# A change to a kernel

A Trainium2 kernel in Tile for eight cores. Each change is traced through the code before it is run; then its result is given, and at the end why.

## The inputs

From the reference program:

~~~python
kernel_name = 'mk_vit_tower_d1_tok_img4096_r4_a9e5e8'
~~~

The reference program's inputs, by name, type and shape, before any split over the cores:

~~~text
x: bfloat16 [32, 64, 64, 2]
L0_tok_A_abslog: bfloat16 [64, 64]
L0_tok_A_phase: bfloat16 [64, 64]
L0_attn_Wq: bfloat16 [1024, 4096]
L0_attn_Wk: bfloat16 [1024, 1024]
L0_attn_Wv: bfloat16 [1024, 1024]
L0_attn_Wo: bfloat16 [4096, 1024]
L0_ffn_gate_w: bfloat16 [8, 1024]
L0_ffn_base_w: bfloat16 [1024, 1024]
L0_ffn_base_b: bfloat16 [1024]
L0_ffn_lora_A: bfloat16 [8, 16, 1024]
L0_ffn_lora_B: bfloat16 [8, 1024, 16]
~~~

## The kernel

This version passes the check below.

~~~python
import math
import ml_dtypes
import numpy as np
from concourse import mybir
from concourse.kernels.custom_comms.mesh import tile_mesh_alltoall_device
from concourse.kernels.custom_comms.operand import get_peer_info
from concourse.libnrt import PhysicalAddress, logical_to_physical_core_id
BF = mybir.dt.bfloat16
F32 = mybir.dt.float32
ALU = mybir.AluOpType
ACT = mybir.ActivationFunctionType
AX = mybir.AxisListType
GROUP = [list(range(8))]
CORES = ("core_a", "core_b", "hbm")
TWO_PI = 2.0 * math.pi
ROUND = 1.5 * 2.0**23
GCLAMP = 80.0
def input_shard_spec():
    return {
        "x": (None, CORES, None, None),
        "L0_tok_A_abslog": (CORES, None),
        "L0_tok_A_phase": (CORES, None),
    }
def _tables():
    p = np.arange(128)
    t = p % 64
    c = {}
    c["ident"] = np.eye(128)
    same = (p[:, None] // 64) == (p[None, :] // 64)
    tri = (t[:, None] <= t[None, :]).astype(np.float64) - (t[:, None] <= 31)
    c["tri"] = np.where(same, tri, 0.0)
    half = np.arange(64)
    inv = 1.0 / 10000.0 ** (2.0 * half / 128)
    fr = t[:, None] * inv[None, :]
    cos, sin = np.cos(fr), np.sin(fr)
    c["cosk"] = np.concatenate([cos, cos], 1)
    c["sink"] = np.concatenate([-sin, sin], 1)
    s = 1.0 / math.sqrt(128.0)
    c["cosq"] = c["cosk"] * s
    c["sinq"] = c["sink"] * s
    col = np.arange(64)
    valid = col[None, :] <= t[:, None]
    c["madd"] = np.tile(np.where(valid, 0.0, -1e30), (1, 4))
    c["m01"] = np.where(valid, 1.0, 0.0)
    c["ones"] = np.full((128, 128), 1.0 / 1024)
    names = ["ident", "tri", "cosk", "sink", "cosq", "sinq", "madd", "m01", "ones"]
    pos, at = {}, 0
    for n in names:
        pos[n] = (at, at + c[n].shape[1])
        at += c[n].shape[1]
    bf = np.concatenate([c[n] for n in names], 1).astype(ml_dtypes.bfloat16)
    main, fine = np.arange(128.0), 128.0 * np.arange(8)
    bm = np.zeros((8, 1152))
    for h in range(8):
        bm[h, 128 * h : 128 * h + 128] = main
        bm[h, 1024 + 16 * h : 1040 + 16 * h] = np.concatenate([fine, fine])
    bp = np.zeros((26, 1152))
    left = bm / TWO_PI
    for k in range(3):
        bp[8 * k : 8 * k + 8] = left.astype(ml_dtypes.bfloat16).astype(np.float64)
        left = left - bp[8 * k : 8 * k + 8]
    quarter = np.tile(np.repeat([0.25, 0.5], 8), 8)
    bp[24] = np.concatenate([np.full(1024, 0.25), quarter])
    bp[25] = np.concatenate([np.zeros(1024), quarter + 0.25])
    half = np.zeros((2, 128))
    half[0, 0:64] = half[1, 64:128] = 1.0
    return bf, pos, *(a.astype(ml_dtypes.bfloat16) for a in (half, bm, bp))
def kernel(tc, ins, outs):
    nc = tc.nc
    out = outs[0]
    bf_np, pos, half_np, bm_np, bp_np = _tables()
    cb_d = nc.inline_tensor(bf_np, name="cb_table")
    bm_d = nc.inline_tensor(bm_np, name="bm_table")
    bp_d = nc.inline_tensor(bp_np, name="bp_table")
    half_d = nc.inline_tensor(half_np, name="half_table")
    x_d, al_d, ph_d = ins["x"], ins["L0_tok_A_abslog"], ins["L0_tok_A_phase"]
    wq_d, wk_d, wv_d, wo_d = (ins["L0_attn_W" + n] for n in "qkvo")
    gw_d, bw_d, bb_d = ins["L0_ffn_gate_w"], ins["L0_ffn_base_w"], ins["L0_ffn_base_b"]
    la_d, lb_d = ins["L0_ffn_lora_A"], ins["L0_ffn_lora_B"]
    V, S, G, T = nc.vector, nc.scalar, nc.gpsimd, nc.tensor
    def after(inst, *earlier):
        for e in earlier:
            tc.add_manual_dep(
                inst.ins,
                e.ins.name,
                mybir.DependencyInfo(mybir.DependencyClass.NoSync, mybir.DependencyReason.DATA),
                reason="engine order",
            )
        return inst
    with tc.sbuf_pool(name="main", bufs=1) as mp, tc.psum_pool(name="ps", bufs=1) as pp:
        def bank(tag, bufs=1, dt=F32):
            return pp.tile([128, 512 if dt == F32 else 1024], dt, tag=tag, bufs=bufs, name=tag)
        mm_ps = lambda name="mm": bank("mm", 2)
        tr_ps = lambda name="tr": bank("tr", 1, BF)
        sa_ps = lambda name="sa": bank("sa")
        pt_ps = lambda name="pt": bank("pt")
        ot_ps = lambda name="ot": bank("ot")
        ac_ps = lambda name="ac": bank("ac", 2)
        NLE = "natural_log_exp_and_others"
        ring = tc.sbuf_pool(name="ring", bufs=5)
        wp = ring.__enter__()
        tokp = tc.sbuf_pool(name="tokp", bufs=1)
        kp = tokp.__enter__()
        NID = 128
        cb = mp.tile([128, bf_np.shape[1]], BF, name="cb")
        alm = kp.tile([8, 2, 64], BF, name="alm")
        alp = kp.tile([26, 2, 64], BF, name="alp")
        bm = kp.tile([8, 1152], BF, name="bm")
        bp = kp.tile([26, 1152], BF, name="bp")
        xs = kp.tile([128, 2, 128], BF, name="xs")
        for k in range(3):
            nc.sync.dma_start(out=alp[8 * k : 8 * k + 8], in_=ph_d[:, :].unsqueeze(1).broadcast_to([8, 2, 64]))
        nc.scalar.dma_start(out=bp[:], in_=bp_d[:, :])
        nc.scalar.dma_start(out=alp[24:26].rearrange("h d n -> h (d n)"), in_=half_d[:, :])
        nc.sync.dma_start(out=alm[:], in_=al_d[:, :].unsqueeze(1).broadcast_to([8, 2, 64]))
        nc.scalar.dma_start(out=bm[:], in_=bm_d[:, :])
        idt = mp.tile([128, 128], BF, name="idt")
        nc.scalar.dma_start(out=idt[:], in_=cb_d[:, 0:NID])
        S.preload_act_table_set(NLE)
        nc.sync.dma_start(
            out=xs[:], in_=x_d[:, :, :, :].rearrange("(a c) h n r -> (c h) a (n r)", a=2)
        )
        cst = {n: cb[:, a:b] for n, (a, b) in pos.items()}
        ident = idt[:]
        if True:
            def wchunk(src, gate=None, pool=None, tag="w"):
                w = (pool or wp).tile([128, 4096], BF, tag=tag, name=tag)
                v = w[:].rearrange("p (a n) -> p a n", a=src.shape[1])
                if gate is not None:
                    G.tensor_copy(w[0:1, 0:1], gate)
                nc.sync.dma_start(out=v, in_=src)
                return v
            rows = lambda d, n: d[n * 512 : (n + 1) * 512, :].rearrange("(k p) n -> p k n", p=128)
            cols = lambda d, n: d[:, n * 512 : (n + 1) * 512].rearrange("(k p) n -> p k n", p=128)
            bw = [wchunk(rows(bw_d, n)) for n in range(2)]
            nc.sync.dma_start(out=cb[:], in_=cb_d[:, :])
            la = mp.tile([128, 1024], BF, name="la")
            nc.sync.dma_start(out=la[:], in_=la_d[:, :, :].rearrange("e r d -> (e r) d"))
            gw = mp.tile([8, 1024], BF, name="gw")
            nc.sync.dma_start(out=gw[:], in_=gw_d[:, :])
            lb = kp.tile([128, 8, 8, 16], BF, name="lb")
            nc.sync.dma_start(out=lb[:], in_=lb_d[:, :, :].rearrange("e (p k) r -> p e k r", k=8))
            bias = mp.tile([1, 1024], BF, name="bias")
            nc.sync.dma_start(out=bias[:], in_=bb_d[:].unsqueeze(0))
            wk = [wchunk(cols(wk_d, 0))]
            lbk = mp.tile([128, 8, 8, 16], BF, name="lbk")
            G.tensor_copy(lbk[:].rearrange("p k e r -> p e k r"), lb[:])
            aps = ot_ps("aps")
            def outer(w, c0, c1, ps):
                a, t = ((alm, bm), (alp, bp))[w]
                T.matmul(ps, lhsT=a[:].rearrange("h d n -> h (d n)"), rhs=t[:, c0:c1], start=True, stop=True)
                return ps
            for w, a in enumerate((alm, alp)):
                T.matmul(
                    aps[:, 8 * w : 8 * w + 8],
                    lhsT=a[0:8].rearrange("h d n -> h (d n)"),
                    rhs=ident[0:8, 0:8],
                    start=True,
                    stop=True,
                )
            angj_ps, magj_ps = (outer(w, 1024, 1152, aps[:, 128 + 128 * w : 256 + 128 * w]) for w in (1, 0))
            ang_ps = [outer(1, 512 * i, 512 * i + 512, mm_ps()[:]) for i in range(2)]
            mag_ps = [outer(0, 512 * i, 512 * i + 512, ac_ps()[:]) for i in range(2)]
            ang = kp.tile([128, 2, 512], F32, name="ang")
            mag = kp.tile([128, 2, 512], F32, name="mag")
            tab = kp.tile([128, 8, 128], BF, name="tab")
            fj = kp.tile([128, 3, 128], F32, name="fj")
            tv = tab[:].rearrange("p (i h) k -> p i (h k)", i=2)
            sm = kp.tile([128, 12, 2, 8], F32, name="sm")
            apt = kp.tile([128, 2, 8], F32, name="apt")
            s3 = lambda k: sm[:, k]
            def frac(y, r):
                V.tensor_scalar(r, y, ROUND, ROUND, op0=ALU.add, op1=ALU.subtract)
                return V.tensor_tensor(r, y, r, op=ALU.subtract)
            V.tensor_copy(apt[:], aps[:, 0:16].rearrange("p (w h) -> p w h", w=2))
            eA = kp.tile([128, 8], F32, name="eA")
            exps = [S.activation(fj[:, 2], magj_ps, ACT.Exp), S.activation(eA[:], apt[:, 0], ACT.Exp)]
            for i in range(2):
                exps.append(S.activation(mag[:, i], mag_ps[i], ACT.Exp))
            V.tensor_scalar(s3(1)[:, 0], apt[:, 1], 1.0 / TWO_PI, 0.25, op0=ALU.mult, op1=ALU.add)
            V.tensor_scalar(s3(1)[:, 1], apt[:, 1], 1.0 / TWO_PI, None, op0=ALU.mult)
            frac(s3(1), s3(0))
            frac(angj_ps, fj[:, 1])
            sins = [after(S.activation(fj[:, 1], fj[:, 1], ACT.Sin, scale=TWO_PI), *exps)]
            sins.append(after(S.activation(s3(2), s3(0), ACT.Sin, scale=TWO_PI), *exps))
            for i in range(2):
                frac(ang_ps[i], ang[:, i])
                sins.append(after(S.activation(ang[:, i], ang[:, i], ACT.Sin, scale=TWO_PI), *exps))
                G.tensor_tensor(tv[:, i], mag[:, i], ang[:, i], op=ALU.mult)
            nle = after(S.preload_act_table_set(NLE), *sins)
            V.tensor_scalar(s3(3)[:, 1], s3(0)[:, 1], TWO_PI, None, op0=ALU.mult)
            V.tensor_copy(s3(3)[:, 0], apt[:, 0])
            V.tensor_tensor(s3(4), s3(3), s3(3), op=ALU.mult)
            V.tensor_tensor(s3(5)[:, 0], s3(4)[:, 0], s3(4)[:, 1], op=ALU.add)
            V.reciprocal(s3(5)[:, 1], s3(5)[:, 0])
            V.scalar_tensor_tensor(
                s3(6), s3(3), 2.0, s3(5)[:, 1].unsqueeze(1).broadcast_to([128, 2, 8]), op0=ALU.mult, op1=ALU.mult
            )
            b2 = lambda ap: ap.unsqueeze(1).broadcast_to([128, 2, 8])
            V.tensor_tensor(s3(7), s3(2), b2(eA[:]), op=ALU.mult)
            V.tensor_scalar(s3(7)[:, 0], s3(7)[:, 0], -1.0, None, op0=ALU.add)
            V.tensor_tensor(s3(8), s3(7), b2(s3(6)[:, 0]), op=ALU.mult)
            V.tensor_tensor(s3(9), s3(7), b2(s3(6)[:, 1]), op=ALU.mult)
            V.tensor_tensor(s3(10)[:, 0], s3(8)[:, 0], s3(9)[:, 1], op=ALU.add)
            V.tensor_tensor(s3(10)[:, 1], s3(8)[:, 1], s3(9)[:, 0], op=ALU.subtract)
            xd = kp.tile([128, 2, 2, 2, 64], BF, name="xd")
            for r in range(2):
                src = xs[:].rearrange("p a (n r) -> p a r n", r=2)[:, :, r, :]
                G.tensor_copy(xd[:, r], src.unsqueeze(2).broadcast_to([128, 2, 2, 64]))
            cr = bank("pt")
            for r in range(2):
                for a in range(2):
                    k = (2 * r + a) * 128
                    T.matmul(
                        cr[:, k : k + 128],
                        lhsT=xd[:, r, a].rearrange("p d n -> p (d n)"),
                        rhs=ident,
                        start=True,
                        stop=True,
                    )
            crs = kp.tile([128, 2, 8, 32], BF, name="crs")
            for r in range(2):
                after(S.copy(crs[:, r], cr[:, 256 * r : 256 * r + 256].rearrange("p (c h) -> p h c", h=8)), sins[1])
            pq = kp.tile([128, 3, 8, 2, 8], F32, name="pq")
            pab = kp.tile([128, 2, 8, 8], BF, name="pab")
            w1 = kp.tile([128, 8, 8, 32], BF, name="w1")
            w2 = kp.tile([128, 8, 8, 32], BF, name="w2")
            send = kp.tile([128, 8, 256], BF, name="send")
            sv = send[:].rearrange("p s (h j c) -> p h j s c", h=8, j=8)
            V.tensor_tensor(pq[:, 2].rearrange("p h w j -> p (h w j)"), fj[:, 1], fj[:, 2], op=ALU.mult)
            t2 = pq[:, 2].rearrange("p h w j -> p h (w j)")
            for k in range(2):
                V.tensor_tensor(
                    pq[:, k].rearrange("p h w j -> p h (w j)"),
                    t2,
                    s3(10)[:, k].unsqueeze(2).broadcast_to([128, 8, 16]),
                    op=ALU.mult,
                )
            V.tensor_tensor(pab[:, 0], pq[:, 0, :, 0], pq[:, 1, :, 1], op=ALU.add)
            V.tensor_tensor(pab[:, 1], pq[:, 0, :, 1], pq[:, 1, :, 0], op=ALU.subtract)
            for h0, h1, k, eng in ((0, 4, 0, V), (0, 4, 1, V), (4, 6, 1, G), (4, 6, 0, V), (6, 8, 1, G), (6, 8, 0, V)):
                n = h1 - h0
                eng.tensor_tensor(
                    (w1, w2)[k][:, h0:h1],
                    crs[:, k, h0:h1].unsqueeze(2).broadcast_to([128, n, 8, 32]),
                    pab[:, k, h0:h1].unsqueeze(3).broadcast_to([128, n, 8, 32]),
                    op=ALU.mult,
                )
            for q in range(4):
                hp = (mm_ps, mm_ps, ot_ps, sa_ps)[q]()
                for k in range(2):
                    h = 2 * q + k
                    o = hp[:, 256 * k : 256 * k + 256]
                    for i, w in enumerate((w1, w2)):
                        last = T.matmul(o, lhsT=tab[:, h], rhs=w[:, h].rearrange("p j c -> p (j c)"), start=i == 0, stop=i == 1)
                    i4 = o.rearrange("p (j s c) -> p j s c", j=8, s=8)
                    (S.copy if q < 2 else V.tensor_copy)(sv[:, h], i4)
            rec = mp.tile([128, 8, 256], BF, name="rec")
            def keep_warm(src, n):
                ps = bank("pt")
                for _ in range(n):
                    T.matmul(ps[:, 0:256], lhsT=ident, rhs=src, start=True, stop=True)
            keep_warm(send[:, 0], 8)
            tile_mesh_alltoall_device(tc, rec[:], send[:], replica_groups=GROUP)
            rv = rec[:].rearrange("p r (h j c) -> p (r h) j c", h=8, j=8)
            rj = rec[:].rearrange("p r (h j c) -> p j (r h) c", h=8, j=8)
            stat = sa_ps("stat")
            mu = stat[:, 0:256].rearrange("p (h c) -> p h c", c=4)
            sq = mp.tile([128, 2, 8, 128], BF, name="sq")
            hT = mp.tile([128, 8, 4, 64], BF, name="hT")
            hc = mp.tile([128, 8, 4, 64], BF, name="hc")
            rstd = mp.tile([128, 2], F32, name="rstd")
            epst = mp.tile([128, 1], F32, name="epst")
            V.memset(epst[:], 1e-5)
            for j in range(8):
                mean = T.matmul(mu, lhsT=cst["ones"], rhs=rj[:, j], start=j == 0, stop=j == 7)
            var = ot_ps("var")
            for tt in range(2):
                cs = slice(2 * tt, 2 * tt + 2)
                for j in range(0, 8, 4):
                    V.tensor_tensor(
                        hc[:, j : j + 4, cs, :].rearrange("p j c h -> p j h c"),
                        rj[:, j : j + 4, :, cs],
                        mu[:, :, cs].unsqueeze(1).broadcast_to([128, 4, 64, 2]),
                        op=ALU.subtract,
                    )
                S.square(sq[:, tt], hc[:, :, cs, :].rearrange("p j c h -> p j (c h)"))
            def variance(tt):
                v = var[:, tt : tt + 1]
                for j in range(8):
                    T.matmul(v, lhsT=sq[:, tt, j, :], rhs=cst["ones"][:, 0:1], start=j == 0, stop=j == 7)
                after(S.activation(rstd[:, tt : tt + 1], v, ACT.Ln, bias=epst[:]), nle)
                S.activation(rstd[:, tt : tt + 1], rstd[:, tt : tt + 1], ACT.Exp, scale=-0.5)
            wt_ps = lambda: pp.tile([128, 1024], BF, tag="ac", bufs=2, name="wt")
            baseT = mp.tile([128, 8, 1024], BF, name="baseT")
            for i in range(2):
                for j in range(0, 8, 2):
                    t = wt_ps()
                    for k in range(2):
                        for o in range(4):
                            turn = T.transpose(
                                t[:, (4 * k + o) * 128 : (4 * k + o) * 128 + 128],
                                bw[i][:, o, (j + k) * 128 : (j + k) * 128 + 128],
                                ident,
                            )
                            if 4 * i + j // 2 > 1:
                                after(turn, last if 4 * i + j // 2 < 5 else mean)
                    S.copy(baseT[:, j : j + 2, 512 * i : 512 * i + 512], t[:].rearrange("p (j o) -> p j o", j=2))
            xl = lambda j, tt: hc[:, j, 2 * tt : 2 * tt + 2, :].rearrange("p c h -> p (c h)")
            gate = rec[0:1, 0, 0:1]
            one = mp.tile([1, 128], BF, name="one")
            V.memset(one[:], 1.0)
            wv = [wchunk(cols(wv_d, 0), gate)]
            wqs = [wchunk(cols(wq_d, g), gate) for g in range(2)]
            wk.append(wchunk(cols(wk_d, 1), gate))
            for j in range(8):
                G.tensor_copy(hT[:, j].rearrange("p c h -> p h c"), rj[:, j])
            tokp.__exit__(None, None, None)
            wop = tc.sbuf_pool(name="wop", bufs=1, reuse_waits="tile")
            wo_pool = wop.__enter__()
            workp = tc.sbuf_pool(name="workp", bufs=1, reuse_waits="tile")
            kw = workp.__enter__()
            def proj(ps, w, tt):
                for j in range(8):
                    T.matmul(ps[:], lhsT=xl(j, tt), rhs=w[:, j, :], start=j == 0, stop=j == 7)
            def bc(ap, n):
                return ap.unsqueeze(1).broadcast_to([128, n, 128])
            def rope(dst, src, cos, sin, tmp, eng):
                V.tensor_tensor(dst, src, bc(cos, 4), op=ALU.mult)
                V.tensor_tensor(
                    tmp.rearrange("p h (w d) -> p h w d", w=2),
                    src.rearrange("p h (w d) -> p h w d", w=2)[:, :, ::-1, :],
                    sin.rearrange("p (w d) -> p w d", w=2).unsqueeze(1).broadcast_to([128, 4, 2, 64]),
                    op=ALU.mult,
                )
                eng.tensor_tensor(dst, dst, tmp, op=ALU.add)
            def work(shape, dt, name, bufs=2):
                return kw.tile(shape, dt, tag=name, bufs=bufs, name=name)
            Vn = mp.tile([128, 2, 1024], BF, name="Vn")
            kT = mp.tile([128, 8, 2, 2, 128], BF, name="kT")
            eG = mp.tile([128, 2, 1024], BF, name="eG")
            b4 = lambda ap, n: ap.unsqueeze(2).broadcast_to([128, 4, n])
            def scaled(ps, tt):
                qb = work([128, 4, 128], BF, "qb", 4)
                S.mul(qb[:].rearrange("p h d -> p (h d)"), ps[:], rstd[:, tt : tt + 1])
                return qb
            def feature_softmax(qb):
                nm = work([128, 4], F32, "nm", 4)
                Z = work([128, 4], F32, "Z", 4)
                rZ = work([128, 4], F32, "rZ", 4)
                E = work([128, 4, 128], BF, "E", 3)
                V.tensor_reduce(nm[:], qb[:], axis=AX.X, op=ALU.max, negate=True)
                for h in range(4):
                    S.activation(E[:, h, :], qb[:, h, :], ACT.Exp, bias=nm[:, h : h + 1], accum_out=Z[:, h : h + 1])
                V.reciprocal(rZ[:], Z[:])
                G.tensor_tensor(E[:], E[:], b4(rZ[:], 128), op=ALU.mult)
                return E
            def keys(n, tr):
                kbs = []
                for tt in range(2):
                    ps = mm_ps("kps")
                    proj(ps, wk[n], tt)
                    if n == 0:
                        variance(tt)
                    kbs.append(scaled(ps, tt))
                values(n)
                for tt, kb in enumerate(kbs):
                    E = feature_softmax(kb)
                    kb2 = kb[:].rearrange("p h d -> p (h d)")
                    kf = work([128, 512], F32, "kf", 1)
                    na = work([128, 512], BF, "na", 1)
                    V.scalar_tensor_tensor(na[:], kb2, -1.0, kb2, op0=ALU.mult, op1=ALU.max)
                    S.activation(kf[:], na[:], ACT.Exp, scale=-1.0)
                    S.activation(kf[:], kf[:], ACT.Ln, bias=1.0)
                    gg = work([128, 512], BF, "gg", 1)
                    V.scalar_tensor_tensor(gg[:], kb2, 0.0, kf[:], op0=ALU.min, op1=ALU.subtract)
                    gp = sa_ps("gp")
                    T.matmul(gp[:], lhsT=cst["tri"], rhs=gg[:], start=True, stop=True)
                    gc = work([128, 512], F32, "gc", 1)
                    V.tensor_scalar(gc[:], gp[:], GCLAMP * 16, -GCLAMP * 16, op0=ALU.min, op1=ALU.max)
                    S.activation(eG[:, tt, n * 512 : n * 512 + 512], gc[:], ACT.Exp, scale=1.0 / 16)
                    en = work([128, 4, 128], BF, "en", 1)
                    S.activation(en[:].rearrange("p h d -> p (h d)"), gc[:], ACT.Exp, scale=-1.0 / 16)
                    kt = work([128, 8, 128], BF, "qr", 3)
                    tmp = work([128, 4, 128], BF, "tmp", 2)
                    V.tensor_tensor(kt[:, 4:8, :], E[:], en[:], op=ALU.mult)
                    rope(kt[:, 0:4, :], kb[:], cst["cosk"], cst["sink"], tmp[:], G)
                    t = tr()
                    for h in range(8):
                        T.transpose(t[:, h * 128 : h * 128 + 128], kt[:, h, :], ident)
                    V.tensor_copy(
                        kT[:, 4 * n : 4 * n + 4, :, tt, :],
                        t[:].rearrange("p (w h s) -> p h w s", w=2, h=4),
                    )
            def values(n):
                for tt in range(2):
                    ps = mm_ps("vps")
                    proj(ps, wv[n], tt)
                    if n == 0:
                        V.tensor_scalar(Vn[:, tt, 0:512], ps[:], rstd[:, tt : tt + 1], None, op0=ALU.mult)
                    else:
                        S.mul(Vn[:, tt, 512:1024], ps[:], rstd[:, tt : tt + 1])
            keys(0, wt_ps)
            laT = mp.tile([128, 8, 136], BF, name="laT")
            t = wt_ps()
            for j in range(8):
                T.transpose(t[:, j * 128 : j * 128 + 128], la[:, j * 128 : j * 128 + 128], ident)
            S.copy(laT[:, :, 0:128], t[:].rearrange("p (j e) -> p j e", j=8))
            t = wt_ps()
            for j in range(8):
                T.transpose(t[:, j * 8 : j * 8 + 8], gw[:, j * 128 : j * 128 + 128], ident[0:8, 0:8])
            S.copy(laT[:, :, 128:136], t[:, 0:64].rearrange("p (j e) -> p j e", j=8))
            lbT = mp.tile([128, 1024], BF, name="lbT")
            t = wt_ps()
            for j in range(8):
                T.transpose(t[:, j * 128 : j * 128 + 128], lbk[:, j].rearrange("p e r -> p (e r)"), ident)
            S.mul(lbT[:].rearrange("p (d k) -> p k d", k=8), t[:].rearrange("p (k d) -> p k d", k=8), 2.0)
            oT = mp.tile([128, 32, 2, 64], BF, name="oT")
            wo = []
            acc0 = [ac_ps(), ac_ps()]
            def resid(acc, tt):
                for n in range(2):
                    for j in range(4):
                        T.matmul(
                            acc[n][:, j * 128 : j * 128 + 128],
                            lhsT=hT[:, 4 * n + j, 2 * tt : 2 * tt + 2, :].rearrange("p c h -> p (c h)"),
                            rhs=ident,
                            start=j == 0,
                            stop=False,
                            skip_group_check=True,
                        )
            def outproj(acc, o, g):
                for k in range(4):
                    for n in range(2):
                        T.matmul(
                            acc[n][:],
                            lhsT=o[:, k].rearrange("p c t -> p (c t)"),
                            rhs=wo[g][:, k, n * 512 : n * 512 + 512],
                            start=False,
                            stop=g == 7 and k == 3,
                            skip_group_check=True,
                        )
            resid(acc0, 0)
            LAST = 5
            order = [(g, tt) for g in range(LAST) for tt in range(2)]
            order += [(g, tt) for tt in range(2) for g in range(LAST, 8)]
            for g, tt in order:
                if (g, tt) == (2, 0):
                    keys(1, tr_ps)
                if len(wo) == g:
                    if g == 0:
                        wv.append(wchunk(cols(wv_d, 1)))
                    if g < 6:
                        wqs.append(wchunk(cols(wq_d, g + 2)))
                    wo.append(wchunk(rows(wo_d, g), None, wo_pool, "wo%d" % g))
                if True:
                    ps = mm_ps("qps")
                    proj(ps, wqs[g], tt)
                    qb = scaled(ps, tt)
                    E = feature_softmax(qb)
                    qr = work([128, 8, 128], BF, "qr", 3)
                    tmp = work([128, 4, 128], BF, "tmp", 2)
                    V.tensor_tensor(
                        qr[:, 4:8, :], E[:], bc(eG[:, tt, g * 128 : g * 128 + 128], 4), op=ALU.mult
                    )
                    rope(qr[:, 0:4, :], qb[:], cst["cosq"], cst["sinq"], tmp[:], G)
                    t = tr_ps()
                    for h in range(8):
                        T.transpose(t[:, h * 128 : h * 128 + 128], qr[:, h, :], ident)
                    qT = work([128, 2, 2, 4, 64], BF, "qT", 2)
                    t5 = t[:].rearrange("p (w h c s) -> p w c h s", w=2, h=4, c=2)
                    for w in range(2):
                        V.tensor_copy(qT[:, w], t5[:, w])
                    sa = sa_ps()
                    T.matmul(sa[:, 0:256], lhsT=ident, rhs=cst["madd"], start=True, stop=False, skip_group_check=True)
                    for w in range(2):
                        for c in range(2):
                            for pr in range(2):
                                k = w * 256 + (pr * 2 + c) * 64
                                T.matmul(
                                    sa[:, k : k + 64],
                                    lhsT=qT[:, w, c, 2 * pr : 2 * pr + 2, :].rearrange("p h s -> p (h s)"),
                                    rhs=kT[:, g, w, tt, 64 * c : 64 * c + 64],
                                    start=False,
                                    stop=True,
                                    skip_group_check=True,
                                )
                    s4 = sa[:, 0:256].rearrange("p (k s) -> p k s", k=4)
                    a4 = sa[:, 256:512].rearrange("p (k s) -> p k s", k=4)
                    ns = work([128, 4], F32, "ns", 4)
                    Zs = work([128, 4], F32, "Zs", 4)
                    rs = work([128, 4], F32, "rs", 4)
                    P = work([128, 4, 64], BF, "P", 2)
                    M = work([128, 4, 64], BF, "M", 2)
                    V.tensor_reduce(ns[:], s4, axis=AX.X, op=ALU.max, negate=True)
                    for k in range(4):
                        S.activation(P[:, k, :], s4[:, k, :], ACT.Exp, bias=ns[:, k : k + 1], accum_out=Zs[:, k : k + 1])
                    V.scalar_tensor_tensor(
                        M[:], a4, 3e38, cst["m01"].unsqueeze(1).broadcast_to([128, 4, 64]), op0=ALU.min, op1=ALU.mult
                    )
                    V.reciprocal(rs[:], Zs[:])
                    G.tensor_tensor(P[:], P[:], b4(rs[:], 64), op=ALU.mult)
                    V.tensor_tensor(M[:], M[:], P[:], op=ALU.add)
                    ot = [ot_ps()[:, 0:256], pt_ps()[:]]
                    pt = ot[1][:, 0:128].bitcast(BF)
                    ot[1] = ot[1][:, 256:512]
                    for pr in range(2):
                        T.transpose(
                            pt[:, pr * 128 : pr * 128 + 128], M[:, 2 * pr : 2 * pr + 2].rearrange("p c s -> p (c s)"), ident
                        )
                    MT = work([128, 256], BF, "MT", 2)
                    V.tensor_copy(MT[:], pt)
                    for c in range(2):
                        T.matmul(
                            ot[c],
                            lhsT=Vn[64 * c : 64 * c + 64, tt, g * 128 : g * 128 + 128],
                            rhs=MT[64 * c : 64 * c + 64, :],
                            start=True,
                            stop=True,
                        )
                    ov = work([128, 4, 2, 64], BF, "ov", 3)[:] if tt == 0 else oT[:, 4 * g : 4 * g + 4]
                    for c in range(2):
                        S.mul(ov[:, :, c, :], ot[c].rearrange("p (h t) -> p h t", h=4), 0.5)
                    if tt == 0:
                        outproj(acc0, ov, g)
            workp.__exit__(None, None, None)
            workp = tc.sbuf_pool(name="workf", bufs=1, reuse_waits="tile")
            kw = workp.__enter__()
            x2T = kw.tile([128, 2, 8, 128], BF, name="x2T")
            pieces = [(tt, n) for tt in range(2) for n in range(2)]
            fos = [kw.tile([128, 1024], BF, name="fo%d" % tt) for tt in range(2)]
            def norm(tt, acc):
                st = work([128, 2, 6], F32, "st", 2)
                for n in range(2):
                    V.bn_stats(st[:, n, :], acc[n][:])
                mv = work([128, 2], F32, "mv", 2)
                V.bn_aggr(mv[:], st[:])
                rs2 = work([128, 2], F32, "rs2", 2)
                S.activation(rs2[:, 0:1], mv[:, 1:2], ACT.Ln, bias=epst[:])
                S.activation(rs2[:, 0:1], rs2[:, 0:1], ACT.Exp, scale=-0.5)
                x2 = work([128, 1024], BF, "x2", 2)
                V.scalar_tensor_tensor(rs2[:, 1:2], mv[:, 0:1], -1.0, rs2[:, 0:1], op0=ALU.mult, op1=ALU.mult)
                V.tensor_scalar(x2[:, 0:512], acc[0][:], mv[:, 0:1], rs2[:, 0:1], op0=ALU.subtract, op1=ALU.mult)
                S.activation(x2[:, 512:1024], acc[1][:], ACT.Identity, scale=rs2[:, 0:1], bias=rs2[:, 1:2])
                t = tr_ps()
                for j in range(8):
                    T.transpose(t[:, j * 128 : j * 128 + 128], x2[:, j * 128 : j * 128 + 128], ident)
                xf = x2T[:, tt].rearrange("p j t -> p (j t)")
                V.tensor_copy(xf[:, 0:512], t[:, 0:512])
                S.copy(xf[:, 512:1024], t[:, 512:1024])
            def route(tt):
                lw = ot_ps("lw")
                for j in range(8):
                    T.matmul(lw[:, 0:136], lhsT=x2T[:, tt, j, :], rhs=laT[:, j, :], start=j == 0, stop=j == 7)
                lg = lw[:, 128:136]
                m8 = work([128, 8], F32, "m8", 2)
                V.max(m8[:], lg)
                nmx = work([128, 4], F32, "nmx", 2)
                V.tensor_scalar(nmx[:, 0:1], m8[:, 0:1], -1.0, None, op0=ALU.mult)
                S.activation(nmx[:, 2:4], m8[:, 0:2], ACT.Exp, bias=nmx[:, 0:1], accum_out=nmx[:, 1:2])
                ex = work([128, 8], F32, "ex", 2)
                S.activation(ex[:], lg, ACT.Exp, bias=nmx[:, 0:1])
                sel = work([128, 8], F32, "sel", 2)
                V.tensor_scalar(sel[:], lg, m8[:, 1:2], None, op0=ALU.is_ge)
                V.reciprocal(nmx[:, 0:1], nmx[:, 1:2])
                wz = work([128, 8], F32, "wz", 2)
                V.scalar_tensor_tensor(wz[:], ex[:], nmx[:, 0:1], sel[:], op0=ALU.mult, op1=ALU.mult)
                low = work([128, 8, 16], BF, "low", 2)
                V.tensor_tensor(
                    low[:], lw[:, 0:128].rearrange("p (e r) -> p e r", e=8), wz[:].unsqueeze(2).broadcast_to([128, 8, 16]), op=ALU.mult
                )
                t = pt_ps()[:].bitcast(BF)
                T.transpose(t[:, 0:128], low[:].rearrange("p e r -> p (e r)"), ident)
                lowT = work([128, 128], BF, "lowT", 2)
                V.tensor_copy(lowT[:], t[:, 0:128])
                return lowT
            def ffn(tt, n, acc, lowT):
                cs = slice(n * 512, n * 512 + 512)
                mm = lambda l, r, stop=False: T.matmul(acc[n][:], lhsT=l, rhs=r, start=False, stop=stop, skip_group_check=True)
                for j in range(8):
                    mm(x2T[:, tt, j, :], baseT[:, j, cs])
                mm(one[:], bias[:, cs])
                mm(lowT[:], lbT[:, cs], True)
                (V.tensor_copy if n == 0 else S.copy)(fos[tt][:, cs], acc[n][:])
            norm(0, acc0)
            low0 = route(0)
            ffn(0, 0, acc0, low0)
            acc1 = [mm_ps(), mm_ps()]
            resid(acc1, 1)
            for g in range(8):
                outproj(acc1, oT[:, 4 * g : 4 * g + 4], g)
            norm(1, acc1)
            ffn(0, 1, acc0, low0)
            low1 = route(1)
            for n in range(2):
                ffn(1, n, acc1, low1)
            every = [wp.tile([128, 7, 512], BF, tag="w", name="every") for _ in pieces]
            oview = lambda tt, n: out[:, :, n * 512 : n * 512 + 512].rearrange("(r t c) h d -> t (c h) r d", r=8, t=2)[tt]
            with tc.collective(replica_groups=GROUP, shared_outs=[e[:] for e in every], sems=len(pieces)) as cc:
                for arm in tc.SwitchCoreId([mybir.EngineType.Pool, mybir.EngineType.SP]):
                    rank = arm.logical % 8
                    base = arm.logical - rank
                    at = lambda r: PhysicalAddress.from_phys(
                        logical_to_physical_core_id(base + r, arm.node_id_4), node_id=arm.node_id_4
                    )
                    if rank:
                        to = get_peer_info(arm.pa, at(0))
                        for (tt, n), e, sem in zip(pieces, every, cc.sems):
                            cc.remote_dma(
                                e[:, rank - 1, :],
                                fos[tt][:, n * 512 : n * 512 + 512],
                                remote_sem=sem,
                                pid=to.peer_pid,
                                routing_id=to.peer_routing_id,
                                dma_engine_mask=to.peer_dma_mask,
                            )
                    else:
                        cc.wait_entry_barrier(synchronizes=[e[:] for e in every])
                        total = sum(get_peer_info(at(r), at(0)).peer_dma_mask.bit_count() for r in range(1, 8))
                        for e, sem in zip(every, cc.sems):
                            cc.wait_inc(sem, total, acquire=[e[:]])
                        for (tt, n), e in zip(pieces, every):
                            nc.sync.dma_start(out=oview(tt, n)[:, 0, :], in_=fos[tt][:, n * 512 : n * 512 + 512])
                            nc.sync.dma_start(out=oview(tt, n)[:, 1:8, :], in_=e[:])
        workp.__exit__(None, None, None)
        wop.__exit__(None, None, None)
        ring.__exit__(None, None, None)
~~~

## The check

Each version is built for the chip and then run in the instruction-level simulator with its race detector on. The run must end, and the outputs must be finite and agree with the reference within bounds. A version can fail by a data race, a semaphore race, a deadlock, NaN or inf, wrong values, a read of memory that it has not written, or a refusal by the build. The simulator fills memory that was never written with NaN and refuses most reads of bytes that still belong to an earlier tile. Tile gives a tile its slot at its first write; tiles of one tag take their slots in the order in which the code first writes them, while other ready work may be reordered; a deadlock over slots is found when the kernel is built.

## Change 1, to the kernel above

~~~diff
--- before.py
+++ after.py
@@ -64,14 +64,16 @@
     bp[25] = np.concatenate([np.zeros(1024), quarter + 0.25])
     half = np.zeros((2, 128))
     half[0, 0:64] = half[1, 64:128] = 1.0
-    return bf, pos, *(a.astype(ml_dtypes.bfloat16) for a in (half, bm, bp))
+    bmp = np.zeros((26, 2304))
+    bmp[0:8, 0:1152] = bm
+    bmp[:, 1152:2304] = bp
+    return bf, pos, half.astype(ml_dtypes.bfloat16), bmp.astype(ml_dtypes.bfloat16)
 def kernel(tc, ins, outs):
     nc = tc.nc
     out = outs[0]
-    bf_np, pos, half_np, bm_np, bp_np = _tables()
+    bf_np, pos, half_np, bmp_np = _tables()
     cb_d = nc.inline_tensor(bf_np, name="cb_table")
-    bm_d = nc.inline_tensor(bm_np, name="bm_table")
-    bp_d = nc.inline_tensor(bp_np, name="bp_table")
+    bmp_d = nc.inline_tensor(bmp_np, name="bmp_table")
     half_d = nc.inline_tensor(half_np, name="half_table")
     x_d, al_d, ph_d = ins["x"], ins["L0_tok_A_abslog"], ins["L0_tok_A_phase"]
     wq_d, wk_d, wv_d, wo_d = (ins["L0_attn_W" + n] for n in "qkvo")
@@ -105,17 +107,17 @@
         cb = mp.tile([128, bf_np.shape[1]], BF, name="cb")
         alm = kp.tile([8, 2, 64], BF, name="alm")
         alp = kp.tile([26, 2, 64], BF, name="alp")
-        bm = kp.tile([8, 1152], BF, name="bm")
-        bp = kp.tile([26, 1152], BF, name="bp")
+        bmp = kp.tile([26, 2304], BF, name="bmp")
         xs = kp.tile([128, 2, 128], BF, name="xs")
-        for k in range(3):
-            nc.sync.dma_start(out=alp[8 * k : 8 * k + 8], in_=ph_d[:, :].unsqueeze(1).broadcast_to([8, 2, 64]))
-        nc.scalar.dma_start(out=bp[:], in_=bp_d[:, :])
-        nc.scalar.dma_start(out=alp[24:26].rearrange("h d n -> h (d n)"), in_=half_d[:, :])
+        idt = mp.tile([128, 128], BF, name="idt")
+        dup = lambda k: (alp[8 * k : 8 * k + 8], ph_d[:, :].unsqueeze(1).broadcast_to([8, 2, 64]))
+        nc.sync.dma_start(*dup(0))
+        nc.scalar.dma_start(out=bmp[:], in_=bmp_d[:, :])
+        nc.sync.dma_start(*dup(1))
+        nc.scalar.dma_start(*dup(2))
+        G.dma_start(out=alp[24:26].rearrange("h d n -> h (d n)"), in_=half_d[:, :])
+        G.dma_start(out=idt[:], in_=cb_d[:, 0:NID])
         nc.sync.dma_start(out=alm[:], in_=al_d[:, :].unsqueeze(1).broadcast_to([8, 2, 64]))
-        nc.scalar.dma_start(out=bm[:], in_=bm_d[:, :])
-        idt = mp.tile([128, 128], BF, name="idt")
-        nc.scalar.dma_start(out=idt[:], in_=cb_d[:, 0:NID])
         S.preload_act_table_set(NLE)
         nc.sync.dma_start(
             out=xs[:], in_=x_d[:, :, :, :].rearrange("(a c) h n r -> (c h) a (n r)", a=2)
@@ -147,7 +149,7 @@
             G.tensor_copy(lbk[:].rearrange("p k e r -> p e k r"), lb[:])
             aps = ot_ps("aps")
             def outer(w, c0, c1, ps):
-                a, t = ((alm, bm), (alp, bp))[w]
+                a, t = ((alm, bmp[0:8, 0:1152]), (alp, bmp[:, 1152:2304]))[w]
                 T.matmul(ps, lhsT=a[:].rearrange("h d n -> h (d n)"), rhs=t[:, c0:c1], start=True, stop=True)
                 return ps
             for w, a in enumerate((alm, alp)):
@@ -452,7 +454,7 @@
                         wv.append(wchunk(cols(wv_d, 1)))
                     if g < 6:
                         wqs.append(wchunk(cols(wq_d, g + 2)))
-                    wo.append(wchunk(rows(wo_d, g), None, wo_pool, "wo%d" % g))
+                    wo.append(wchunk(rows(wo_d, g), None if g else gate, wo_pool, "wo%d" % g))
                 if True:
                     ps = mm_ps("qps")
                     proj(ps, wqs[g], tt)
~~~

### Trace

1. Hunks in order.
 - `_tables` packs `bm` and `bp` into `bmp` of shape (26, 2304) and returns four values.
 - `kernel` unpacks four names and makes one inline tensor `bmp_d`.
 - The tiles `bm` and `bp` become one tile `bmp` in pool `kp`. `idt` is declared earlier in `mp`. The three phase loads are split over sync and scalar through `dup`, and the `half_d` and `idt` loads move to the GpSimd queue.
 - `outer` takes its table from slices of `bmp`.
 - The `wo` load for g = 0 is passed `gate` instead of None, which adds one GpSimd copy into tile `wo0`.

2. Table contents. `bmp[0:8, 0:1152] = bm` and `bmp[:, 1152:2304] = bp` copy float64 values that are then rounded once to bfloat16, as each array was before. `bp` is fully built by then: rows 0 to 23 hold three bfloat16 pieces, and row 24 and row 25 hold the quarter offsets. Rows 8 to 25 of the left half come from `np.zeros`. The return has four items: bf, pos, half, bmp. The unpacking is `bf_np, pos, half_np, bmp_np`, also four. The name `half` at that line is the (2, 128) array, not the earlier `np.arange(64)`. Values and order agree.

3. Are old names still read anywhere? `bm_d`, `bp_d`, `bm_np`, `bp_np`, and the tiles `bm`, `bp` appeared in the inline tensors, the two loads and `outer`. All of those places are edited. In `_tables` the locals `bm` and `bp` remain defined. Nothing undefined is left.

4. `outer` operands. The pair is now `(alm, bmp[0:8, 0:1152])` or `(alp, bmp[:, 1152:2304])`, and `rhs=t[:, c0:c1]` slices an access pattern a second time.
 - w = 1, c0 = 1024, c1 = 1152: columns 2176 to 2304 of `bmp`, 26 partitions, against lhsT `alp` of [26, 128].
 - w = 0, same columns: 1024 to 1152, partitions 0 to 8, against `alm` of [8, 128].
 - w = 1, i = 0: columns 1152 to 1664; i = 1: 1664 to 2176.
 - w = 0, i = 1: columns 512 to 1024.
 
 The contraction sizes agree, 8 with 8 and 26 with 26, and both operands start at partition 0. The outputs are 128 or 512 fp32 columns, within one 2 KiB bank, and their places are unchanged. The slices stay inside the 2304 columns.

5. Who writes `bmp` before the first read? `nc.scalar.dma_start(out=bmp[:], in_=bmp_d[:, :])` writes all 26 rows and 2304 columns. The reading matmuls depend on that whole-tile write, and Tile gives them the wait. Joining the tables makes the magnitude matmuls wait for the larger load, which is a matter of time only.

6. Space in `kp`. Two tiles of 1152 × 2 = 2304 bytes become one of 4608 bytes per partition. 2304 is 18 × 128, so joining them adds no padding. No growth.

7. Is every row of `alp` written? `dup(0)` writes rows 0 to 8 on sync, `dup(1)` rows 8 to 16 on sync, `dup(2)` rows 16 to 24 on scalar, and the GpSimd load rows 24 to 26. These are disjoint and cover 26 rows. `dup(k)` evaluates at the call, so there is no late binding of k. The tuple is (destination, source), and `dma_start` takes those two positionally, destination first. The source is [8, 64] widened to [8, 2, 64], matching the destination slice.

8. Could the matmul on `alp[0:8]` or the full `alp` run before one of the queues has landed? Four DMAs on three queues now feed one tile. The Trainium skill says that DMA completion is known only through the completion semaphore, and not from issue order. Tile makes a matmul wait for the DMAs that write what it reads, so moving a load to another queue can change which semaphore is waited on, not whether there is a wait.

9. Are the two loads legal on GpSimd? `half_d` to `alp[24:26]` is bfloat16 to bfloat16, 2 rows of 256 bytes, viewed as "h (d n)" with the partition in dim 0. `idt[:]` from `cb_d[:, 0:NID]` is 128 rows of 256 bytes, also bfloat16. Neither transposes, and a plain copy is allowed there. The Trainium skill gives the descriptor rings a fixed carveout of 16 KiB per partition and names overflow as a cause of hangs; 2 and 128 short rows are far from a pattern that would fill it. A Vector instruction in a 2-port mode can delay descriptor writing, which costs time and makes no cycle, since the Vector instruction does not wait while holding the port. `idt` is declared before its use, and `ident = idt[:]` still follows.

10. Pool queue neighbours at the start. After the two DMA issues comes `G.tensor_copy(lbk..., lb[:])`, which waits only on the `lb` load. The DMA issues wait on nothing. No loop of waits arises.

11. The gate on `wo0`. `wo.append(wchunk(rows(wo_d, g), None if g else gate, ...))`: at g = 0 the gate is `rec[0:1, 0, 0:1]`, shape [1, 1] bfloat16; for g = 1 to 7 it is None, as before. In `wchunk`, `G.tensor_copy(w[0:1, 0:1], gate)` writes one element of the new tile, both operands in SBUF at partition 0. `rec` lives in `mp` to the end and is written whole by the all-to-all before this line, so the read is of written bytes. `gate` is defined well above the loop.

12. Does the later DMA collide with that copy? `nc.sync.dma_start(out=v, in_=src)` covers all 4096 columns of `wo0`, including element 0. That is a write after a write on one tile, and Tile orders it. The element ends with the weight value, so no stray activation value reaches `outproj`.

13. Slot question: `wop` opens after `tokp` exits, with `reuse_waits="tile"`, so the first write of `wo0` may have to await earlier `tokp` tiles such as `lb`. That first write moves from the SP queue to the Pool queue. Could Pool then hold an instruction that a `tokp` reader needs? All readers of `tokp` tiles are written earlier, among them the `lbk` copy, the `xd` copies, the `tv` products, the `w1` and `w2` products, the head matmuls and the all-to-all reading `send`. Readers on Pool itself precede `wo0` through their dependencies, because the gate reads `rec`, which the exchange fills from `send`, and that hangs on the `tab`, `w1` and `w2` work. `lbk` depends only on a load placed before the gated ring loads. The inner code of the exchange is not printed, but it is issued before this copy and does not read `wo0`.

14. Could the SP queue jam? The order at g = 0 is `wv[1]`, `wqs[2]`, `wo0`. With 5 ring slots the tiles run bw0, bw1, wk0, wv0, wq0, wq1, wk1, wv1, wq2; so wv1 reuses the wk0 slot after `keys(0)` projections, and wq2 reuses the wv0 slot after `values(0)`. Neither needs `wo0`. The `wo0` DMA then waits on the Pool copy, which waits on `rec` and the slot. Pool work queued ahead of the copy, such as the softmax products of `keys(0)`, needs `wk0`, loaded earlier. The chain runs forward only.

15. Weighing. Tables, shapes and coverage agree, and every moved load keeps a tracked wait. The riskiest new access is the Pool write into `wo0` over memory of the old `tokp` pool; Tile's wait for the users of earlier tiles on those bytes closes it, and the full DMA into `v` replaces the element. What remains is the unseen code of the exchange beside software-generated DMAs. The forecast is that the version passes.

Verdict before the run: it passes the check (chance of passing: 91 in 100).

### Result

The version passed the check.

## Why change 1 passed

A near version read memory that it had not written, or went out of bounds:

~~~text
concourse.bass_interp.WorkerFailure: Worker process crashed during simulation: 1 (exit code 1), 2 (exit code 1), 3 (exit code 1), 4 (exit code 1), 5 (exit code 1), 6 (exit code 1), 7 (exit code 1), 8 (exit code 1)
Worker 1 raised ValueError: ph3_110: access pattern [[512, 3], [1, 512]] at element offset 0, with 2-byte elements, spans bytes [0, 1024) of each partition, counted from the tensor's first byte there, but the tensor's bytes there are [0, 128). On trn2 a run past the end does not wrap into the next partition: it lands on whatever is allocated after the tensor in the same one. Keep the access inside the tensor, or allocate one tensor that covers the whole range
[cut]
~~~

From that version to this one:

~~~diff
--- before.py
+++ after.py
@@ -109,16 +109,15 @@
         alp = kp.tile([26, 2, 64], BF, name="alp")
         bmp = kp.tile([26, 2304], BF, name="bmp")
-        ph3 = kp.tile([24, 64], BF, name="ph3")
         xs = kp.tile([128, 2, 128], BF, name="xs")
         idt = mp.tile([128, 128], BF, name="idt")
+        dup = lambda k: (alp[8 * k : 8 * k + 8], ph_d[:, :].unsqueeze(1).broadcast_to([8, 2, 64]))
+        nc.sync.dma_start(*dup(0))
         nc.scalar.dma_start(out=bmp[:], in_=bmp_d[:, :])
-        nc.sync.dma_start(
-            out=ph3[:].rearrange("(k h) n -> k h n", k=3), in_=ph_d[:, :].unsqueeze(0).broadcast_to([3, 8, 64])
-        )
-        V.tensor_copy(alp[0:24], ph3[:].unsqueeze(1).broadcast_to([24, 2, 64]))
-        nc.scalar.dma_start(out=alp[24:26].rearrange("h d n -> h (d n)"), in_=half_d[:, :])
+        nc.sync.dma_start(*dup(1))
+        nc.scalar.dma_start(*dup(2))
+        G.dma_start(out=alp[24:26].rearrange("h d n -> h (d n)"), in_=half_d[:, :])
+        G.dma_start(out=idt[:], in_=cb_d[:, 0:NID])
         nc.sync.dma_start(out=alm[:], in_=al_d[:, :].unsqueeze(1).broadcast_to([8, 2, 64]))
         S.preload_act_table_set(NLE)
-        nc.sync.dma_start(out=idt[:], in_=cb_d[:, 0:NID])
         nc.sync.dma_start(
             out=xs[:], in_=x_d[:, :, :, :].rearrange("(a c) h n r -> (c h) a (n r)", a=2)
~~~

The easiest place to break was the threefold copy of the phase rows into `alp`. The near version replicated them in one DMA into a staging tile `ph3`, which a `V.tensor_copy` then widened into `alp`. That DMA had the destination `ph3[:].rearrange("(k h) n -> k h n", k=3)`. That view steps k by 8 rows of 64 elements, a step of 512. The message shows it as `[[512, 3], [1, 512]]`, spanning bytes [0, 1024) of a partition where the tensor has [0, 128).

The rule stands in the Trainium skill's DMA page: an SBUF-side pattern takes its partition from dim 0 only, and later dims run along that partition, past the tensor's end. The message states the second half: a run past the end does not wrap into the next partition.

Here `dup = lambda k: (alp[8 * k : 8 * k + 8], ...)` keeps dim 0 as eight single rows. The repetition over d lies inside the row of 2 × 64 elements (256 bytes), and the widening is on the DRAM source, which may repeat. The three calls and the load of `alp[24:26]` fill all 26 rows before the matmuls in `outer` read them.

The joined table holds because `bmp[0:8, 0:1152]` and `bmp[:, 1152:2304]` both start at partition 0 and stay inside the 2304 columns that one load writes. The gated `wo0` copy reads `rec` after the exchange wrote it, and the full load then replaces its element.

The trace in hindsight. The forecast was right. Step 7 decided it: three disjoint eight-row destinations plus rows 24 to 26, with the d repetition inside each row; step 4 closes the table slices. Step 7 matched shapes but did not state the dim 0 rule that the near version broke. Step 10's "The DMA issues wait on nothing" is read from the code, where nothing earlier writes or reads `idt` or `alp[24:26]`; the waits that Tile placed are not printed. Steps 13 and 15 rest on the unprinted exchange code, as they partly say. The pass settles for the checker the doubts over the GpSimd loads and the gated `wo0` slot; on a chip they are not run.

To carry over. When a DMA that replicates rows into an SBUF tile is regrouped, check that only dim 0 of the SBUF-side pattern steps partitions and that every later dim stays inside one partition's row.
